# A change to a kernel

A Trainium2 kernel in raw Bass. Each change is traced through the code before it is run; then its result is given, and at the end why.

## The inputs

From the reference program:

~~~python
kernel_name = 'mk_gnn_preln_d4_gnn_r32_34ef06'
~~~

The reference program's inputs, by name, type and shape:

~~~text
x: float32 [3125, 256]
src: int32 [53125]
dst: int32 [53125]
edge_attr_4: float32 [53125, 4]
edge_attr_64: float32 [53125, 64]
L0_gnn_gamma: float32 [256]
L0_gnn_beta: float32 [256]
L0_gnn_W1: float32 [256, 256]
L0_gnn_a_src1: float32 [4, 64]
L0_gnn_a_dst1: float32 [4, 64]
L0_gnn_b1: float32 [256]
L0_gnn_W2: float32 [256, 256]
L0_gnn_a_src2: float32 [8, 32]
L0_gnn_a_dst2: float32 [8, 32]
L0_gnn_b2: float32 [256]
L0_gnn_Wu: float32 [512, 256]
L0_gnn_bu: float32 [256]
L1_gnn_mlp_w: float32 [5, 512, 256]
L1_gnn_mlp_b: float32 [5, 256]
L1_gnn_ew1: float32 [5, 1, 128]
L1_gnn_ew2: float32 [5, 3, 128]
L1_gnn_bn_g: float32 [5, 256]
L1_gnn_bn_b: float32 [5, 256]
L2_gnn_W: float32 [256, 256]
L2_gnn_b: float32 [256]
L3_gnn_W1: float32 [256, 576]
L3_gnn_b1: float32 [256]
L3_gnn_W2: float32 [256, 256]
L3_gnn_b2: float32 [256]
L3_gnn_W_ih: float32 [768, 256]
L3_gnn_b_ih: float32 [768]
L3_gnn_W_hh: float32 [768, 256]
L3_gnn_b_hh: float32 [768]
~~~

## The kernel

This version passes the check below. Parts that the changes do not touch are left out, as marked.

~~~python
from contextlib import ExitStack
import numpy as np
import concourse.bass as bass
from concourse import mybir
F32 = mybir.dt.float32
F16 = mybir.dt.float16
BF16 = mybir.dt.bfloat16
I32 = mybir.dt.int32
U32 = mybir.dt.uint32
ALU = mybir.AluOpType
ACT = mybir.ActivationFunctionType
AX = mybir.AxisListType
# ... lines 13 to 106 left out
def program(nc, a, out):
    top = ExitStack()
    with top:
# ... lines 110 to 121 left out
        def is_first(j):
            return isinstance(j, int) and j == 0
# ... lines 124 to 135 left out
        ident_bf = sb("ident_bf", [P, P], BF16)
# ... lines 137 to 162 left out
        mask = sb("mask", [P, 2, 2 * P], BF16, early)
# ... lines 164 to 188 left out
        with ExitStack() as ctx:
# ... lines 190 to 203 left out
            with nc.Block() as block:
# ... lines 205 to 225 left out
                def _(dve):
# ... lines 227 to 235 left out
                    o.did(nc.vector.tensor_scalar(ident_bf[:], iota_row[:], pidx[:, 0:1], None, ALU.is_equal))
# ... lines 237 to 257 left out
                def _(pe):
                    pe.wait_ge(hist_zero, 1)
                    pe.nop().then_inc(hots_used, 2)
                    with pe.Fori(0, HJ // HB) as b:
                        pe.wait_ge(hots_ready, b + 1)
                        for j in range(HB):
                            last = nc.tensor.matmul(
                                hist[:], lo_hot[:, bass.ds(b % 2, 1), j, :].rearrange("p o n -> p (o n)"),
                                hi_hot[:, bass.ds(b % 2, 1), j, :].rearrange("p o n -> p (o n)"),
                                start=False, stop=True, skip_group_check=True)
# ... lines 268 to 331 left out
        with ExitStack() as ctx:
# ... lines 333 to 387 left out
            with nc.Block() as block:
# ... lines 389 to 462 left out
                def _(dve):
# ... lines 464 to 512 left out
                    o.did(nc.vector.memset(mask[:, 0, P:], 1.0))
                    o.did(nc.vector.memset(mask[:, 1, 0:P], LATE))
                    o.did(TS(mask[:, 0, 0:P], lower[:], LATE - 1.0, 1.0, ALU.mult, ALU.add))
                    o.did(TS(mask[:, 1, P:], lower[:], LATE - 1.0, 1.0, ALU.mult, ALU.add))
# ... lines 517 to 544 left out
                    for c in range(PRE):
                        if c >= 4:
                            o.need(n - 3)
                        n = o.did(nc.vector.scalar_tensor_tensor(
                            pre_same[:, c % 4, :], pre_rep[:, c // 4, c % 4 // 2 * (2 * P):(c % 4 // 2 + 1) * (2 * P)], key_raw[:, c:c + 1],
                            mask[:, c % 2, :], ALU.is_equal, ALU.mult, accum_out=number_pre[:, c:c + 1]))
# ... lines 551 to 599 left out
        with ExitStack() as ctx:
# ... lines 601 to 669 left out
            with nc.Block() as block:
# ... lines 671 to 681 left out
                def _(pe):
                    def turn(t):
                        pe.wait_ge(z_ready, t + 1)
                        if t >= 2:
                            pe.wait_ge(zT_sb, t - 1)
                        for k in range(2):
                            m = nc.tensor.transpose(p_zT[t % 2][:, k, :], zs[:, t % 2, k * P:(k + 1) * P], ident[:])
                        m.then_inc(zT_ps, 1)
                    turn(0)
                    for t in range(NT):
                        if t + 1 < NT:
                            turn(t + 1)
# ... lines 694 to 733 left out
        def within(j, ahead):
            return not isinstance(j, int) or j + ahead < GROUPS
        with ExitStack() as ctx:
# ... lines 737 to 739 left out
            with ExitStack() as inner:
# ... lines 741 to 766 left out
                p_out = [ps(f"p_out{q}", [P, 2, 512], F32, inner) for q in range(2)]
                rows_in = [sem(f"a_rows_in{r}") for r in range(4)]
                rep_in = [sem(f"a_rep_in{q}") for q in range(2)]
                (idx_ready, scores_ready, turned_in, run_ready, run_turned, rhs_ready, hot_ready, away_ready, tops, fall_ready, hi_ready,
                 scale_ready, hotT_ready, tab_ready, arg_ready, weight_ready, msg_ready, sums_ready, added, place_ready,
                 keys_used, apart_ready, g_order) = (sem("a_" + x) for x in (
                     "idx_ready", "scores_ready", "turned_in", "run_ready", "run_turned", "rhs_ready", "hot_ready", "away_ready", "tops",
                     "fall_ready", "hi_ready", "scale_ready", "hotT_ready", "tab_ready", "arg_ready", "weight_ready", "msg_ready",
                     "sums_ready", "added", "place_ready", "keys_used", "apart_ready", "order"))
# ... lines 776 to 779 left out
                with nc.Block() as block:
                    @block.sync
                    def _(sp):
                        def work(g, k, i):
                            q = k % 2
                            first, n = PARTS[k]
                            if not (isinstance(g, int) and g < 2):
# ... lines 787 to 800 left out
                    def _(act):
                        def indices(g, r):
                            nc.scalar.copy(idx[r][:], src_step[:, bass.ds(g * U, U)]).then_inc(idx_ready, 1)
                        def take_scores(g, r, i):
                            act.wait_ge(rows_in[r], i * 64 + 64)
                            if not (isinstance(g, int) and g == 0):
                                act.wait_ge(turned_in, g)
                            nc.scalar.copy(scores[:].rearrange("p (u h) -> p u h", u=U), slots(r)).then_inc(scores_ready, 1)
                        def edge_hot(g, r):
                            if not (isinstance(g, int) and g < 4):
                                act.wait_ge(sums_ready, g - 3)
                            if not (isinstance(g, int) and g == 0):
# ... lines 813 to 830 left out
                        def work(j, k, i):
                            act.wait_ge(arg_ready, j + 1)
                            nc.scalar.activation(slots(k), zz[:], ACT.Exp).then_inc(weight_ready, 1)
                            if within(j, 2):
                                take_scores(j + 2, *after(k, i, 2))
                            if within(j, 1):
                                r, n = after(k, i, 1)
                                node_hot(j + 1, r % 2, n * 2 + r // 2)
                            if within(j, 2):
                                edge_hot(j + 2, (k + 2) % 4)
                            if within(j, 4):
                                indices(j + 4, k)
                            if within(j, 1):
                                rescale(j + 1, (k + 1) % 2)
                            if isinstance(j, int) and j == 3:
# ... lines 846 to 857 left out
                        rounds(act, work)
                    @block.gpsimd
                    def _(pool):
                        def gather(r, u):
                            nc.gpsimd.indirect_dma_start(
                                rows[r][:, u, :], None, att_dram,
                                bass.IndirectOffsetOnAxis(ap=idx[r][:, u:u + 1].bitcast(U32), axis=0)).then_inc(rows_in[r], 16)
                        def pair(r, n, before):
                            pool.wait_ge(placed, before * 16)
                            pool.nop().then_inc(waits_passed, 1)
                            for c in range(2):
                                nc.gpsimd.indirect_dma_start(
                                    count_dram, bass.IndirectOffsetOnAxis(ap=place[r][:, n, c:c + 1].bitcast(U32), axis=0),
                                    number[r][:, 2 * n + c:2 * n + c + 1], None, compute_op=ALU.add).then_inc(placed, 16)
                        def work(j, k, i):
                            ahead = within(j, 3)
                            r, before = (k + 3) % 4, i * BODY + PRE + PARTS[k][0]
                            pool.wait_ge(place_ready, j + 1)
                            if k % 2 == 0:
                                pair(k, 0, before)
                            if ahead:
                                pool.wait_ge(idx_ready, j + 4)
                                if not is_first(j):
                                    pool.wait_ge(sums_ready, j)
                                pool.nop().then_inc(waits_passed, 1)
                                gather(r, 0)
                                if k % 2 == 0:
                                    gather(r, 1)
                            if k % 2 == 0:
                                pair(k, 1, before + 2)
                            else:
                                pair(k, 0, before)
                                if ahead:
                                    gather(r, 1)
                            if ahead:
                                gather(r, 2)
                                gather(r, 3)
                        for g in range(3):
                            pool.wait_ge(idx_ready, g + 1)
                            for u in range(U):
                                gather(g, u)
                        rounds(pool, work)
                        pool.wait_ge(placed, CH * 16)
                        pool.wait_ge(blank_out, 16)
                    @block.tensor
                    def _(pe):
                        def turn(g):
                            pe.wait_ge(scores_ready, g + 1)
                            if not is_first(g):
                                pe.wait_ge(run_ready, g)
                            pe.nop().then_inc(waits_passed, 1)
                            nc.tensor.transpose(p_in[:], scores[:], ident[:]).then_inc(turned_in, 1)
                        def turn_back(g):
                            pe.wait_ge(run_ready, g + 1)
                            if not is_first(g):
                                pe.wait_ge(rhs_ready, g)
                            nc.tensor.matmul(p_run[:].rearrange("p u h -> p (u h)"), run[:], ident[0:U * HW, 0:U * HW],
                                             start=True, stop=True).then_inc(run_turned, 1)
                        def node_tops(g, r):
                            pe.wait_ge(rhs_ready, g + 1)
                            pe.wait_ge(hot_ready, g + 1)
                            if not is_first(g):
                                pe.wait_ge(hi_ready, g)
                            for u in range(U):
                                m = nc.tensor.matmul(p_top[:, u, :], hot[r][:, u, :], rhs[:, u, :], start=True, stop=True)
                            m.then_inc(tops, 1)
                        def look_up(g, tile):
                            pe.wait_ge(hotT_ready, g + 1)
                            pe.wait_ge(hi_ready, g + 1)
                            if not is_first(g):
                                pe.wait_ge(arg_ready, g)
                            for u in range(U):
                                m = nc.tensor.matmul(p_tab[:, u, :], hotT[:, u, :],
                                                     tab[:, bass.ds(tile, 1), :].rearrange("p o h -> p (o h)"), start=True, stop=True)
                            m.then_inc(tab_ready, 1)
                        def add_up(j, k, u):
                            q = k % 2
                            pe.wait_ge(msg_ready, j * U + u + 1)
                            for side in range(2):
                                m = nc.tensor.matmul(p_out[q][:, side, 0:HALF], hot[k][:, u, :], rows[k][:, u, side * HALF:(side + 1) * HALF],
# ... lines 938 to 954 stand in the diff
                            for k in range(4):
                                work(i * 4 + k, k, tiles)
                        turn(0)
                        turn_back(0)
                        node_tops(0, 0)
                        look_up(0, read_registers(nc, group_table, 0, 1, ET.PE, NT - 1)[0])
                        body(0, False)
                        with pe.Fori(1, GROUPS // 4 - 1) as i:
                            body(i, False)
                        body(GROUPS // 4 - 1, True)
                    @block.vector
                    def _(dve):
                        o = Order(dve, g_order)
                        TT, TS, STT = nc.vector.tensor_tensor, nc.vector.tensor_scalar, nc.vector.scalar_tensor_tensor
                        lo, hi = tab[:, :, 0:HW], tab[:, :, HW:]
                        own_slots = acc[:, :, 0:SUMS].rearrange("p t (h c) -> p t h c", h=HW)[:, :, :, HEAD - 1]
                        o.link(TT(hi, own_slots, lo, ALU.add))
                        o.did(nc.vector.memset(own_slots, 1.0))
                        o.did(nc.vector.memset(acc[:, :, SUMS:], 0.0))
                        o.link(STT(hi, hi, 0.2, hi, ALU.mult, ALU.max))
                        def flat(ap):
                            return ap.rearrange("p o s -> p (o s)")
                        def over(ap, n):
                            return ap.unsqueeze(2).broadcast_to([P, HW, n])
                        def run_up(g, q, i):
                            dve.wait_ge(rep_in[q], i * 96 + 96)
                            dve.wait_ge(turned_in, g + 1)
                            nc.vector.tensor_tensor_scan(run[:], pen[q][:], p_in[:], -BIG, ALU.add, ALU.max).then_inc(run_ready, 1)
                        def run_ends(g):
                            grp = bass.ds(g * U, U)
                            dve.wait_ge(run_turned, g + 1)
                            TS(rhs[:, :, HW], last_step[:, grp], PRESENT, None, ALU.mult)
                            TT(rhs[:, :, 0:HW], p_run[:], last_step[:, grp].unsqueeze(2).broadcast_to([P, U, HW]), ALU.mult).then_inc(rhs_ready, 1)
                        def no_edge(g):
                            dve.wait_ge(tops, g + 1)
                            return TS(absent[:], p_top[:, :, HW], -PRESENT, None, ALU.add)
                        def node_max():
                            return TT(found[:], p_top[:, :, 0:HW], absent[:].unsqueeze(2).broadcast_to([P, U, HW]), ALU.add)
                        def group_max():
                            return nc.vector.tensor_reduce(best[:], found[:].rearrange("p u h -> p h u"), AX.X, ALU.max)
                        def with_own(tile):
                            return TT(best[:], best[:], flat(tab[:, bass.ds(tile, 1), 0:HW]), ALU.add)
                        def bent():
                            return STT(best[:], best[:], 0.2, best[:], ALU.mult, ALU.max)
                        def top_of(tile):
                            return TT(best[:], best[:], flat(tab[:, bass.ds(tile, 1), HW:]), ALU.max)
                        def falls(g, q, tile):
                            TT(fall[q][:], flat(tab[:, bass.ds(tile, 1), HW:]), best[:], ALU.subtract).then_inc(fall_ready, 1)
                        def new_top(g, tile):
                            dve.wait_ge(fall_ready, g + 1)
                            TT(flat(tab[:, bass.ds(tile, 1), HW:]), best[:], best[:], ALU.max).then_inc(hi_ready, 1)
                        def alike(g, k, i, n):
                            first, count = PARTS[k]
                            if n == 0 and not (isinstance(g, int) and g < 4):
                                dve.wait_ge(placed, i * (BODY * 16) + (PRE + first + count - BODY) * 16)
                            one = STT(same[:, n, :], key_rep[k % 2][:, n // 2 * 2:n // 2 * 2 + 2, :].rearrange("p u e -> p (u e)"),
                                      column(key_raw, i * BODY + (PRE + first + n)), mask[:, n % 2, :], ALU.is_equal, ALU.mult,
                                      accum_out=number[k][:, n:n + 1])
                            if n == count - 1:
                                one.then_inc(keys_used, 1)
                        def if_first(g, k, i):
                            first, n = PARTS[k]
                            dve.wait_ge(keys_used, g + 1)
                            return STT(place_f[:, 0:n // 2, :].rearrange("p n c -> p (n c)"), number[k][:, 0:n], 0.0,
                                       key_off[:, bass.ds(i * (BODY // 2) + (PRE + first) // 2, n // 2), :].rearrange("p n c -> p (n c)"),
                                       ALU.is_gt, ALU.mult)
                        def at_place(k):
                            n = PARTS[k][1] // 2
                            TT(place[k][:, 0:n, :], place_f[:, 0:n, :], own_place[:].unsqueeze(1).broadcast_to([P, n, 2]),
                               ALU.add).then_inc(place_ready, 1)
                        def edge_places(k, i):
                            if k == 0:
                                return TS(own_tile[:], src_tile[:], column(iota_row, i), None, ALU.is_equal)
                            if k == 1:
                                return nc.vector.tensor_tensor_scan(run_place[:], own_tile[:], own_tile[:], column(offset, i), ALU.add, ALU.max)
                            if k == 2:
                                return TT(run_place[:], run_place[:], own_tile[:], ALU.mult)
                            return TT(place_sum[:], place_sum[:], run_place[:], ALU.add)
                        def weigh(j, k, u):
                            row = heads(rows[k][:, u, 0:SUMS])
                            TT(row[:, :, 0:HEAD - 1], row[:, :, 0:HEAD - 1], row[:, :, HEAD - 1:].broadcast_to([P, HW, HEAD - 1]),
                               ALU.mult).then_inc(msg_ready, 1)
                        def scale_sums(j, q, tile):
                            dve.wait_ge(sums_ready, j + 1)
                            dve.wait_ge(scale_ready, j + 1)
                            if not is_first(j):
                                dve.wait_ge(added, j)
                            own = heads(flat(acc[:, bass.ds(tile, 1), 0:SUMS]))
                            return o.did(TT(own, own, over(scale[q][:], HEAD), ALU.mult))
                        def add_sums(j, q, tile):
                            own = flat(acc[:, bass.ds(tile, 1), :]).rearrange("p (s n) -> p s n", s=2)
                            TT(own, own, p_out[q][:, :, 0:HALF], ALU.add).then_inc(added, 1)
                        def work(j, k, i, tile_before, tile_after):
                            o.enter(j)
                            q, k1, i1 = k % 2, (k + 1) % 4, i + (k + 1) // 4
                            before, ahead = not is_first(j), within(j, 1)
# ... lines 1051 to 1133 left out
                        dve.wait_ge(added, GROUPS)
# ... lines 1135 to 1551 left out
        with ExitStack() as ctx:
# ... lines 1553 to 1580 left out
            with nc.Block() as block:
# ... lines 1582 to 1590 left out
                def _(pe):
                    def turn(t):
                        if t >= 2:
                            pe.wait_ge(taken, t - 1)
                        pe.wait_ge(applied, t + 1)
                        for m in range(2):
                            k = nc.tensor.transpose(p_turn[t % 2][:, m, :], hx[:, t, m * P:(m + 1) * P], ident[:])
                        k.then_inc(turned, 1)
                    turn(0)
                    pe.wait_ge(g_in, 32)
                    for t in range(NT):
                        if t + 1 < NT:
                            turn(t + 1)
# ... lines 1604 to 1710 left out
        with ExitStack() as ctx:
# ... lines 1712 to 1718 left out
            with ExitStack() as inner:
                row_parts = sb("row_parts", [P, NT, 3, D], BF16, inner)
                attr_w = sb("attr_w", [P, D], F32, inner)
                with ExitStack() as inmost:
# ... lines 1723 to 1731 left out
                    with nc.Block() as block:
# ... lines 1733 to 1748 left out
                        def _(pe):
                            def turn(t):
                                if t >= 2:
                                    pe.wait_ge(taken, t - 1)
                                pe.wait_ge(applied, t + 1)
                                for m in range(2):
                                    k = nc.tensor.transpose(p_turn[t % 2][:, m, :], h3[:, t, m * P:(m + 1) * P], ident[:])
                                k.then_inc(turned, 1)
                            turn(0)
                            pe.wait_ge(m_in, 64)
                            for t in range(NT):
                                if t + 1 < NT:
                                    turn(t + 1)
# ... lines 1762 to 1817 left out
                (idx_ready, turn_hot_ready, sum_hot_ready, hotT_ps, attrT_ps, turned_sb, pre_done, pre_added, msg_ready, sums_ready,
                 added, local_ready) = (sem("e_" + x) for x in (
                     "idx_ready", "turn_hot_ready", "sum_hot_ready", "hotT_ps", "attrT_ps", "turned_sb", "pre_done", "pre_added", "msg_ready",
                     "sums_ready", "added", "local_ready"))
# ... lines 1822 to 1829 left out
                with nc.Block() as block:
# ... lines 1831 to 1863 left out
                    def _(pe):
                        pe.nop().then_inc(attrT_ps, 2)
                        def turn(g, q, slot, n):
                            pe.wait_ge(attrs_ready, g + 3)
                            pe.wait_ge(turned_sb, g)
                            for v in range(2):
                                r = nc.tensor.transpose(p_attrT[:, v, :], attrs[q][:, 2 * v:2 * v + 2, :].rearrange("p u c -> p (u c)"), ident[:])
                            r.then_inc(attrT_ps, 1)
                            pe.wait_ge(turn_hot_ready, g + 1)
                            for u in range(4):
                                r = nc.tensor.transpose(p_hotT[:, u, :], turn_hot[q][:, u, :], ident_bf[:])
                            r.then_inc(hotT_ps, 1)
                        def products(g, q, i, tiles):
                            pe.wait_ge(turned_sb, g + 1)
                            pe.wait_ge(pre_added, g + 1)
                            for v in range(2):
                                for half in range(2):
                                    own = slice(half * ED, (half + 1) * ED)
                                    nc.tensor.matmul(p_pre[q][:, half, v, :], attrT[q][own, v, :], attr_w[own, :],
                                                     start=(v == 0), stop=False, skip_group_check=True)
                            for u in range(4):
                                for n in range(3):
                                    r = nc.tensor.matmul(p_pre[q][:, u % 2, u // 2, :], hotT[q][:, u, :],
                                                         row_parts[:, bass.ds(tiles[u], 1), n, :].rearrange("p o d -> p (o d)"),
                                                         start=False, stop=(u >= 2 and n == 2), skip_group_check=True)
                            r.then_inc(pre_done, 1)
                        def add_up(g, q):
                            pe.wait_ge(msg_ready, g + 1)
                            pe.wait_ge(sum_hot_ready, g + 1)
                            for v in range(2):
                                pe.wait_ge(added, g * 4 + 2 * v + 2)
# ... lines 1895 to 1897 left out
                        def pair_of(i, slot, n):
                            tiles = read_registers(nc, by_src_table, i * 8 + 4, 8, ET.PE, NT - 1)
                            products(i * 2 + 1, 1, i, tiles[0:4])
                            turn(i * 2 + 2, 0, slot, n)
                            add_up(i * 2, 0)
                            products(i * 2 + 2, 0, i + 1, tiles[4:8])
                            turn(i * 2 + 3, 1, slot + 1, n)
                            add_up(i * 2 + 1, 1)
                        turn(0, 0, 0, 0)
                        products(0, 0, 0, read_registers(nc, by_src_table, 0, 4, ET.PE, NT - 1))
                        turn(1, 1, 1, 0)
# ... lines 1909 to 1913 left out
                    def _(act):
                        act.nop().then_inc(idx_ready, 2)
                        act.nop().then_inc(attrs_ready, 2)
                        def pack(g, q, slot, n):
                            act.wait_ge(group_in[slot], n * 16 + 16)
                            if not (isinstance(g, int) and g < 2):
# ... lines 1920 to 1935 left out
                        def widen_hot(g, q):
                            act.wait_ge(turn_hot_ready, g + 1)
                            if not (isinstance(g, int) and g < 2):
# ... lines 1939 to 1959 left out
                    def _(dve):
                        TT, TS = nc.vector.tensor_tensor, nc.vector.tensor_scalar
                        dve.nop().then_inc(pre_added, 2)
                        dve.nop().then_inc(added, 4)
# ... lines 1964 to 1985 left out
                        def add_sums(g, q, tiles):
                            for u in range(4):
                                if u % 2 == 0:
                                    dve.wait_ge(sums_ready, g * 2 + u // 2 + 1)
                                dve.wait_ge(added, g * 4 + u + 4)
                                own = agg_sum[:, bass.ds(tiles[u], 1), :].rearrange("p o d -> p (o d)")
                                TT(own, own, p_sum[u // 2][:, u % 2, :], ALU.add).then_inc(added, 1)
# ... lines 1993 to 2008 left out
                        dve.wait_ge(added, SL + 4)
# ... lines 2010 to 2034 left out
            with nc.Block() as block:
# ... lines 2036 to 2055 left out
                def _(pe):
                    def turn(t, q):
                        pe.wait_ge(agg_ready, t + 1)
                        for m in range(2):
                            r = nc.tensor.transpose(p_t[q][:, m, :], agg[q][:, m * P:(m + 1) * P], ident[:])
                        r.then_inc(turns, 1)
                    turn(0, 0)
                    pe.wait_ge(u_in, 80)
                    def work(t, q, i):
                        if not (isinstance(t, int) and t == NT - 1):
                            pe.wait_ge(copies, t + 1)
                            turn(t + 1, 1 - q)
# ... lines 2068 to 2082 left out
                def _(act):
# ... lines 2084 to 2090 left out
                    def work(t, q, i):
                        left = NT - t if isinstance(t, int) else NT
# ... lines 2093 to 2105 left out
                def _(dve):
# ... lines 2107 to 2112 left out
                    def work(t, q, i):
                        o.enter(t)
                        left = NT - t if isinstance(t, int) else NT
# ... lines 2116 to 2175 left out
~~~

## The check

Each version is built for the chip and then run in the instruction-level simulator with its race detector on. The run must end, and the outputs must be finite and agree with the reference within bounds. A version can fail by a data race, a semaphore race, a deadlock, NaN or inf, wrong values, a read of memory that it has not written, or a refusal by the build. The simulator fills memory that was never written with NaN and refuses most reads of bytes that still belong to an earlier tile.

## Change 1, to the kernel above

~~~diff
--- before.py
+++ after.py
@@ -938,17 +938,27 @@
                                                      start=(u == 0), stop=(u == U - 1))
                             if u == U - 1:
                                 m.then_inc(sums_ready, 1)
+                        def keep_clock(k, n):
+                            for i in range(n):
+                                nc.tensor.matmul(p_out[k % 2][:, i % 2, 272:], ident_bf[:], mask[:, 1, 0:240], start=False, stop=True,
+                                                 skip_group_check=True)
                         def work(j, k, tiles):
-                            if within(j, 1):
-                                turn(j + 1)
-                                turn_back(j + 1)
-                                node_tops(j + 1, (k + 1) % 4)
                             if not (isinstance(j, int) and j < 2):
                                 pe.wait_ge(added, j - 1)
+                            if within(j, 1):
+                                keep_clock(k, 3)
+                                turn(j + 1)
+                                keep_clock(k, 3)
+                                turn_back(j + 1)
+                                keep_clock(k, 3)
+                                node_tops(j + 1, (k + 1) % 4)
                             for u in range(U - 1):
+                                keep_clock(k, 3)
                                 add_up(j, k, u)
                             if within(j, 1):
+                                keep_clock(k, 3)
                                 look_up(j + 1, tiles[k])
+                            keep_clock(k, 3)
                             add_up(j, k, U - 1)
                         def body(i, last):
                             tiles = read_registers(nc, group_table, i * 4 + 1, 3 if last else 4, ET.PE, NT - 1)
~~~

### Trace

1. The one hunk, in the PE program of the attention block.
- Adds `keep_clock(k, n)`: n matmuls, stationary `ident_bf[:]`, moving `mask[:, 1, 0:240]`, output `p_out[k % 2][:, i % 2, 272:]`, `start=False`, no semaphore.
- Moves `pe.wait_ge(added, j - 1)` to the head of `work`, ahead of `turn(j + 1)`.
- Calls `keep_clock(k, 3)` before `turn`, `turn_back`, `node_tops`, each `add_up` and `look_up`.

2. Operands. `p_out[q]` is `[P, 2, 512]` F32, so each side is one 2 KiB bank. Columns 272..511 are 240 wide, matching `mask[:, 1, 0:240]`. Both inputs are bf16 in SBUF on 128 partitions. With n = 3 the sides written are 0, 1, 0. Legal for PE; no new tile.

3. Writers of the inputs. `ident_bf` comes from `tensor_scalar(ident_bf[:], iota_row[:], ...)` and `mask[:, 1, 0:P]`, `mask[:, 1, P:]` from the memset and `TS` of earlier blocks. `mask` sits on the stack `early`; `alike` in this same block reads `mask[:, n % 2, :]`, so it is live and written here. The fillers add `LATE` or values up to it into fp32; its value is left out.

4. Overlap with real sums? `add_up` writes `0:HALF`, `add_sums` reads `p_out[q][:, :, 0:HALF]`. `HALF` is left out; the fillers are disjoint if HALF is at most 272. `acc` holds `SUMS` plus a zeroed tail split in two, and the printed lines do not give its width.

5. Written-bits. The Trainium skill, PSUM — Partial Sum Buffer, states that a first matmul clears the bits of the whole bank, and one without that flag adds where the bit is set and overwrites where clear; it warns that a second flagged matmul breaks an open group. The fillers carry `start=False`, so between `add_up` u = 0 and u = U-1 they clear nothing, and they set bits only in columns 272..511. The group's sum is untouched.

6. Bank against DVE. Only `add_sums` reads `p_out[q]`. Bank pair k % 2 in group j was last read by `add_sums(j-2)`, whose `then_inc(added, 1)` brings `added` to j-1. j = 2: wait `added >= 1`, then fillers into `p_out[0]`. j = 3: `added >= 2`, `p_out[1]`. Last group: `within` false, wait `added >= GROUPS-2`, then fillers and `add_up`. The moved wait precedes every filler, which closes the read-then-write side. On the other side, the last filler is issued before `add_up(j, k, U - 1)`, which carries `sums_ready`; the Trainium skill, TensorE: Matmul & The Clock Gate, states that matmuls start and end in program order. `scale_sums` waits `sums_ready >= j + 1` before the read, so no filler is in flight then. j = 0, 1: no earlier reader in this block.

7. Can the earlier wait hang? PE now needs `added >= j-1`, that is `add_sums(j-2)`, before `turn(j+1)`. A cycle needs DVE to wait, directly or through another engine, for `turned_in >= j+2` or for what PE gives after it, before issuing `add_sums(j-2)`. The DVE `work` body is left out. Its header has `tile_before`, `tile_after`, `before` and `ahead = within(j, 1)`, so trip j' serves groups j'-1 and j'+1: `add_sums(j-2)` falls in trip j-1, `run_up(j+1)` in trip j. What trip j-1 needs from PE, among it `turned_in >= j+1`, `tops` and `sums_ready >= j-1`, PE gave in its trips up to j-1. No cycle on the printed lines.

8. First trip, bytes never written. j = 0: the first PE writes into `p_out[0]` are `keep_clock(0, 3)`, before any `start=True` on those banks in this block; j = 1 likewise for `p_out[1]`. Question: does an unflagged matmul read columns 272..511? It does where the bit is set, and the bits belong to physical PSUM, left by earlier blocks. Where set, it adds onto an earlier tensor's data or onto never-written bytes; where clear it overwrites. Which banks `p_out` takes and what earlier matmuls left there is not printed. Any NaN or stale value stays in columns that `add_sums` never reads, and the first `add_up` with `start=True` clears the bits so that the next filler overwrites. It reaches no output; it matters only if the accumulate is treated as a refused read.

9. Neighbours on PE. `turn`, `turn_back`, `node_tops`, `look_up` write other PSUM tensors with their own waits intact. No wait was removed, no count changed.

10. Weighing. Nothing is certain to fail. The possible fault met first is the unflagged accumulate of step 8 in trips 0 and 1; a hang from step 7 is less likely. The riskiest repeated access is the filler write into `p_out[k % 2]`, closed by the moved `pe.wait_ge(added, j - 1)` and by `sums_ready` riding on the later matmul. The forecast is a pass.

Verdict before the run: it passes the check (chance of passing: 66 in 100).

### Result

The version read memory that it had not written, or went out of bounds.

~~~text
RuntimeError: Attempt to read data for psum tensor p_out1 (id: 21) accessed memory that's potentially conflicting with
  - turned3 (line 113, 
~~~

## Trying a fix

Step 8 found this: the refused read of `p_out1` (id 21) is likely trip 1's unflagged `keep_clock(1, 3)`, adding onto bytes of the earlier tensor `turned3` (line 113; message cut there). Fillers before each sum group need `start=True`, for both buffers; fillers inside a group must not have it.

~~~diff
--- before.py
+++ after.py
@@ -939,7 +939,7 @@
                             if u == U - 1:
                                 m.then_inc(sums_ready, 1)
-                        def keep_clock(k, n):
+                        def keep_clock(k, n, first=False):
                             for i in range(n):
-                                nc.tensor.matmul(p_out[k % 2][:, i % 2, 272:], ident_bf[:], mask[:, 1, 0:240], start=False, stop=True,
+                                nc.tensor.matmul(p_out[k % 2][:, i % 2, 272:], ident_bf[:], mask[:, 1, 0:240], start=first, stop=True,
                                                  skip_group_check=True)
                         def work(j, k, tiles):
@@ -947,12 +947,12 @@
                                 pe.wait_ge(added, j - 1)
                             if within(j, 1):
-                                keep_clock(k, 3)
+                                keep_clock(k, 3, True)
                                 turn(j + 1)
-                                keep_clock(k, 3)
+                                keep_clock(k, 3, True)
                                 turn_back(j + 1)
-                                keep_clock(k, 3)
+                                keep_clock(k, 3, True)
                                 node_tops(j + 1, (k + 1) % 4)
                             for u in range(U - 1):
-                                keep_clock(k, 3)
+                                keep_clock(k, 3, u == 0)
                                 add_up(j, k, u)
                             if within(j, 1):
~~~

Three flagged fillers write sides 0, 1, 0, so columns 272..511 of both banks belong to `p_out` before any unflagged filler. No sum group is open then, and `added` shows that the old sums were read. Inside a group the fillers stay unflagged, so its bits survive. The failure came at trip 1, before the moved wait first applies, so a hang there, or a `HALF` above 272, may have been hidden. A pass is still likelier. Chance of passing: 82 in 100.

The patched version passed the check.

The run confirms that flagged fillers before each sum group end the refusal; the patched version was not run on a chip. This cures the fault and keeps every filler. The cause's "Fillers before each sum group need `start=True`" is too wide: by the written-bits a flag on each bank's first filler is enough. "The failure came at trip 1" is likely, not shown.

## Why change 1 failed

Where the written-bit is set, an unflagged matmul adds; the simulator counts that as a read, and the check refuses it on an earlier tile's bytes. Before the change each bank's first write had `start=(u == 0)`. The Trainium skill, PSUM — Partial Sum Buffer, measures an add onto stale data, though it quotes AWS calling it undefined; with `HALF` at most 272 (left out, likely) only the checker objects; on a chip, not run.

The trace in hindsight. Step 8 found the access but weighed it by the wrong test: "It reaches no output; it matters only if the accumulate is treated as a refused read." The check states that most reads of an earlier tile's bytes are refused, and the simulator follows the written-bits, so reaching an output was never the condition. A pass needed clear bits over columns 272..511 in all four banks, and no printed line is shown to clear them before the fillers. `p_out` takes four of the eight banks, and earlier blocks write PSUM from PE, so set bits over old data were likely. Step 10 ranked this fault first, then named as riskiest the race with `add_sums` and forecast a pass with step 8 still open.

Step 7 inferred the DVE order from the few printed lines of `work`. The patched version keeps the moved `added` wait and ends, so that hang does not arise in the simulator.

To carry over. When added matmuls with `start=False` write PSUM columns that no earlier instruction wrote under that tensor's name, find the flagged matmul that reaches each bank before them in the first trips. If there is none, the bits may still be set from an earlier tensor; where they are, the accumulate is refused as a read of an earlier tile's bytes, even where no output uses those columns.
